# A change to a kernel

A Trainium2 kernel in raw Bass. Each change is traced through the code before it is run; then its result is given, and at the end why.

## The inputs

The reference program's inputs, by name, type and shape:

~~~text
x: float32 [16, 64, 256]
ctx_1024: float32 [16, 1601, 256]
L0_xattn_Wq: float32 [256, 256]
L0_xattn_bq: float32 [256]
L0_xattn_Wk: float32 [256, 256]
L0_xattn_bk: float32 [256]
L0_xattn_Wv: float32 [256, 256]
L0_xattn_bv: float32 [256]
L0_xattn_Wo: float32 [256, 256]
L0_xattn_bo: float32 [256]
L0_xattn_w1: float32 [64, 3]
L0_xattn_b1: float32 [64]
L0_xattn_w2: float32 [64, 64]
L0_xattn_b2: float32 [64]
L0_xattn_w3: float32 [1, 64]
L0_xattn_b3: float32 [1]
L0_attn_ln_g: float32 [256]
L0_attn_ln_b: float32 [256]
L0_attn_mix_w: float32 [256, 1, 3]
L0_attn_mix_b: float32 [256]
L0_attn_Wi: float32 [256, 256]
L0_attn_bi: float32 [256]
L0_attn_Wsin: float32 [256, 64]
L0_attn_bsin: float32 [64]
L0_attn_Wd: float32 [256, 64]
L0_attn_bd: float32 [64]
L0_attn_Wsel: float32 [256, 64]
L0_attn_bsel: float32 [64]
L0_attn_Wso: float32 [64, 256]
L0_attn_bso: float32 [256]
L0_attn_Wg: float32 [256, 256]
L0_attn_bg: float32 [256]
L0_attn_Wout: float32 [256, 256]
L0_attn_bout: float32 [256]
L0_ffn_w_gate: float32 [704, 256]
L0_ffn_w_up: float32 [704, 256]
L0_ffn_w_down: float32 [256, 704]
~~~

## The kernel

This version passes the check below. Parts that the changes do not touch are left out, as marked.

~~~python
from contextlib import ExitStack
import concourse.bass as bass
from concourse import mybir
ALU = mybir.AluOpType
ACT = mybir.ActivationFunctionType
AX = mybir.AxisListType
F32 = mybir.dt.float32
F32R = mybir.dt.float32r
I32 = mybir.dt.int32
P = 128
B = 16
SQ = 64
D = 256
DB = D // P
NTOK = B * SQ
TILES = NTOK // P
H = 16
HD = D // H
SK = 1601
NPAIR = H // 2
PPB = NPAIR // DB
# ... lines 22 to 26 left out
KTILES = (SK + P - 1) // P
KLAST = SK - (KTILES - 1) * P
GW = 4 * P
S1U = NCH * NPAIR
VU = (KTILES + 1) // 2
S2U = VU * PPB
DH = 64
SD = 64
# ... lines 35 to 37 left out
FC = FF // 2
# ... lines 39 to 41 left out
VR = D + D // 2
NKF = 2
LOG_T_MAX = 2.302585092994046
LOG_T_MIN = -LOG_T_MAX
STEPS = S1U
# ... lines 47 to 65 stand in the diff
    COL[_n] = sum(w for _, w in COL.values()), _w
NCOL = sum(w for _, w in COL.values())
NCST = 4
QN = 10
WQ_CALLS = 6
# ... lines 71 to 85 stand in the diff
            "c3g1", "dec", "dec2", "drive", "selh", "zero", "scan", "ss", "gg", "y0", "y1", "zm", "zt", "x2a", "x2",
            "bn4", "ag4", "xn4", "gate0", "up0", "gate1", "up1", "outs"]
TD = {n: i for i, n in enumerate(TD_STEPS)}
TD_N = len(TD_STEPS)
TA_STEPS = ["ht0", "ht1", "xst", "dec", "sel", "u0", "u1", "g0", "g1", "xq", "th0", "th1", "hq0", "hq1"]
TA = {n: i for i, n in enumerate(TA_STEPS)}
TA_N = len(TA_STEPS)
class Slot:
    def __init__(self, it, r, b=None):
        self.it, self.r, self.b = it, r, b
        self.first = 1 if b is None else 0
        self.par = r % 2
        self.tail = b is None or b >= 3
    def lin(self, k, c=0):
        return self.it * (2 * k) + (2 * k * self.first + k * self.r + c)
# ... lines 101 to 112 left out
        return s, (S2_AT.index(at) if at in S2_AT else S2U)
    def td(self, name):
        return self.tile(TD_N, 1 if name is None else TD[name] + 2)
    def ta(self, name):
        return self.tile(TA_N, TA[name] + 1)
    def tl(self, use):
        return self.tile(TL_USES, use + 1)
    def qc(self, call):
        return self.tile(2 * QN, QN * (WQ_CALLS + call + 1))
    def q32(self, off):
        return self.it * 128 + 128 * ((self.r + off) // 2 + 1 + self.first)
    def loads(self, w, off):
        return self.it * (16 * VU) + 16 * (VU * self.first + (VU * (self.r + off) + w) // 2 + 1)
    def context_at(self, step):
        return step in CTX_AT and self.has(*((-1, B - 2) if CTX_AT[step][1] else (0, B - 1)))
    def place(self, w, off):
        return (self.par + off + w) % NKF
    def has(self, lo, hi):
        return self.b is None or lo <= self.b <= hi
    def pj(self, n):
        if self.b is None:
            return self.lin(N_M + N_OLD + N_NEW, N_NEW + N_OLD + N_NEW - (N_M + N_OLD + N_NEW) + n)
        full = N_M + N_OLD + N_NEW
        if self.b == -1:
            return n
        if self.b == 0:
            return N_NEW + n
        if self.b <= B - 1:
            return N_NEW + N_OLD + N_NEW + full * (self.b - 1) + n
        return N_NEW + N_OLD + N_NEW + full * (B - 2) + N_M + N_OLD + n
    def after(self, what):
        return next(use + 1 for _, use, w in self.plan() if w == what)
    def plan(self):
        got = []
        for step, what in PJ_PLAN:
            if what[0] == "m":
                ok = self.has(1, B)
            elif what[-1] == 0:
                ok = self.has(0, B - 1)
            else:
                ok = self.has(-1, B - 2)
            if ok:
                got.append((step, self.pj(len(got)), what))
        return got
def need(eng, sem, value):
    if isinstance(value, int) and value <= 0:
        return
    eng.wait_ge(sem, value)
def run(eng, slot):
    for b in (-1, 0, 1, 2):
        slot(Slot((b - 1) // 2, 1 + (b - 1) % 2, b))
    with eng.bass.Fori(0, B // 2 - 2, engines=(eng.engine,), hint_back_edge=True) as it:
# ... lines 165 to 168 left out
def build(nc, t, q_dram, out):
    ctx = ExitStack()
    with ctx:
        def sb(name, shape, dt=F32):
            return ctx.enter_context(nc.sbuf_tensor(name, shape, dt))
        def ps(name):
            return ctx.enter_context(nc.psum_tensor(name, [P, 512], F32))
        def sem(name):
            return ctx.enter_context(nc.semaphore(name))
        ident = sb("ident", [P, P])
        blockmask = sb("blockmask", [P, 4])
        cst = sb("cst", [P, NCST])
        cols = sb("cols", [P, NCOL])
        bvs = sb("bvs", [P, DB, DB])
        bvp = sb("bvp", [P, DB])
        hmask = sb("hmask", [P, DB, H])
# ... lines 185 to 191 stand in the diff
        wst = sb("wst", [P, 3, DB, SD])
        wso = sb("wso", [SD, D])
        late = sb("late", [P, 2 * FT * D + DB * FF])
        gate_raw, up_raw = (late[:, FT * D * i:FT * D * (i + 1)].rearrange("p (a b) -> p a b", b=D) for i in range(2))
        qt = late[:, 0:DB * NTOK].rearrange("p (a b) -> p a b", b=NTOK)
        down_raw = late[:, 2 * FT * D:2 * FT * D + DB * FF].rearrange("p (a b) -> p a b", b=FF)
        gate_t, up_t = (sb(n, [P, DB, FF]) for n in ("gate_t", "up_t"))
        down_t = sb("down_t", [P, FT, D])
        stage = sb("stage", [P, NKF, DB, 2 * P])
        cr = sb("cr", [P, NKF, 2, DB, 2 * P], F32R)
        kt = [sb(f"kt{i}", [P, DB, SK + 1]) for i in range(2)]
        vt = [sb(f"vt{i}", [P, KTILES * VR]) for i in range(2)]
# ... lines 204 to 212 left out
        sx = sb("sx", [P, DB, P])
        shrow = sb("shrow", [P, DB, P], F32R)
# ... lines 215 to 219 left out
        w1b = pring[:, 3, 0:3 * DH].rearrange("p (a b) -> p a b", b=DH)
# ... lines 221 to 224 left out
        feat = [sb(f"feat{i}", [P, 3, NPAIR]) for i in range(2)]
# ... lines 226 to 229 left out
        hid = sb("hid", [DH, 2, H])
        lt = sb("lt", [P, 3, H])
# ... lines 232 to 258 left out
        pjp = ps("pjp")
        tlp = ps("tlp")
        consts_in = sem("consts_in")
        late_in = sem("late_in")
        xt_in = sem("xt_in")
        ctx_in = [sem(f"ctx_in{i}") for i in range(NKF)]
        ctx_hi, ctx_lo = sem("ctx_hi"), sem("ctx_lo")
        q_out = sem("q_out")
        q_in = [sem(f"q_in{i}") for i in range(2)]
        q_zero = sem("q_zero")
        ht_zero = sem("ht_zero")
        setup = sem("setup")
        setup_act = sem("setup_act")
        setup_pool = sem("setup_pool")
        setup_pe = sem("setup_pe")
# ... lines 274 to 279 stand in the diff
        vt_ones = sem("vt_ones")
        fin_c = sem("fin_c")
        qc = sem("qc")
        tl_full = sem("tl_full")
        wt_full, wt_out = sem("wt_full"), sem("wt_out")
        td = sem("td")
        tg = sem("tg")
        ta = sem("ta")
        out_done = sem("out_done")
        def col(name, k=0, n=P):
            return cols[0:n, COL[name][0] + k:COL[name][0] + k + 1]
# ... lines 291 to 294 left out
        def _(sp):
# ... lines 296 to 303 left out
            sp.dma_start(w1b[:, :, :], t["w1b"]).then_inc(consts_in, 16)
            sp.dma_start(cst[:, :], t["cst"][:, 0:NCST]).then_inc(consts_in, 16)
# ... lines 306 to 310 left out
            bias = t["cols"].rearrange("(n a i e) m -> i a e n m", n=2, a=2, i=2)
            for q in range(8):
# ... lines 313 to 315 left out
                sp.dma_start(wo[rows_, :, :], order[g, i, a, :, :, :]).then_inc(consts_in, 16)
                sp.dma_start(bvs[rows_, :, :], bias[i, a, :, :, lo:lo + DB]).then_inc(consts_in, 16)
            def load_context(w, place, batch):
                lo = 2 * P * w
                n = min(2 * P, SK - lo)
                sp.dma_start(stage[:, place, :, 0:n], t["ctx"][batch, :, lo:lo + n]
                             .rearrange("a (c p) k -> p (a c) k", p=P)).then_inc(ctx_in[place], 16)
# ... lines 323 to 327 left out
            def load_queries(par, start):
                src = q_dram[:, span(start, SQ)].rearrange("(g r d) n -> r d g n", g=DB, d=HD)
                for r in range(2 * PPB):
                    i = r % 2
                    sp.dma_start(qbd[par][HD * r:HD * r + HD, :, SQ * i:SQ * i + SQ], src[r, :, :, :]
                                 ).then_inc(q_in[par], 16)
            sp.wait_ge(q_zero, 1)
            load_queries(0, 0)
            def slot(s):
# ... lines 337 to 359 left out
                if s.b == 2:
                    sp.wait_ge(wt_out, WT_USES)
# ... lines 362 to 365 left out
        def _(pe):
            pe.wait_ge(consts_in, 16 * NCONST)
            banks = [s1p[0], s1p[1], s1p[2], s2p[0]]
            for k in range(4):
                g, half = k % 2, k // 2
                pe.wait_ge(setup, SETUP_LN + 4 * (half + 1))
                for j in range(4):
                    mm = nc.tensor.transpose(banks[k][:, P * j:P * j + P], xn[:, 4 * half + j, P * g:P * g + P],
                                             ident[:, :])
                mm.then_inc(setup_pe, 1)
            for k in range(4):
                g, half = k % 2, k // 2
                pe.wait_ge(setup_act, 4)
                for d in range(DB):
                    mm = nc.tensor.matmul(banks[k][:, :], wq[:, d, P * g:P * g + P],
                                          xnt[:, d, 512 * half:512 * half + 512], start=(d == 0), stop=(d == DB - 1))
                mm.then_inc(setup_pe, 1)
            pe.wait_ge(setup_act, 8)
            pe.wait_ge(setup, SETUP_LN + TILES + 4)
# ... lines 385 to 426 stand in the diff
                lo, w = CH[c]
                if u == 0:
                    need(pe, q_in[s.par], s.q32(0))
                if u == (NCH - 1) * NPAIR:
                    need(pe, ks_ready, s.lin(1, 1))
                was, back = before(u)
                need(pe, s1_exp, s.lin(S1U, was + 1 - S1U * back))
                w += c == NCH - 1
                rows = slice(RT * r, RT * r + RT)
                nc.tensor.matmul(s1p[u % 3][:, 0:w], qbd[s.par][rows, g, :], kt[s.par][rows, g, lo:lo + w],
                                 start=True, stop=True).then_inc(s1_full, 1)
            def unit2(v):
                k = 2 * (v // PPB)
                return k, (v + 2) % PPB, [min(P, SK - P * (k + i)) for i in range(min(2, KTILES - k))]
            def scores2(s, units):
                for v in units:
# ... lines 443 to 449 stand in the diff
                                     shrow[rows, :, :].unsqueeze(1).to_broadcast([RT, n, DB, P]),
                                     start=True, stop=False, skip_group_check=True)
                for i in range(len(unit2(units[0])[2])):
                    for g in range(DB):
                        for v in units:
# ... lines 455 to 458 left out
                            mm = nc.tensor.matmul(s2p[v % 2][0:ms[i], at:at + P],
                                                  kt[1 - s.par][rows, g, lo:lo + ms[i]], q2bd[rows, g, :],
                                                  start=False, stop=True, skip_group_check=True)
                            if i == len(ms) - 1 and g == DB - 1:
                                mm.then_inc(s2_full, 1)
            def values(s, v):
                k, r, ms = unit2(v)
                if v == 0:
                    need(pe, vt_ones, 2)
                    need(pe, fin_c, s.lin(FIN_N, FIN_PV - 2 * FIN_N))
                need(pe, s2_exp, s.lin(S2U, v + 1 - S2U))
                for i in range(len(ms)):
                    for g in range(DB):
                        for j in range(2):
                            q = 2 * g + j
                            at = P * (DB * i + g) + SQ * j
                            mm = nc.tensor.matmul(pvp[32 * q:32 * q + 32, SQ * r:SQ * r + SQ],
                                                  vhead(1 - s.par, k + i, ms[i], g, r, j),
                                                  pring[0:ms[i], v % NPR, at:at + SQ],
# ... lines 478 to 484 stand in the diff
                    raw = (gate_raw, up_raw)[use // 3]
                    pe.wait_ge(qc, QN * (2 * (use // 3) + (1 if use % 3 == 0 else 2)))
                    need(pe, wt_out, use)
                    k = use % 3
                    for d in range(DB):
                        for j in range(2):
                            mm = nc.tensor.transpose(tlp[:, 2 * P * d + P * j:2 * P * d + P * j + P],
                                                     raw[:, 2 * k + j, P * d:P * d + P], ident[:, :])
                else:
                    pe.wait_ge(qc, QN * 6)
                    need(pe, wt_out, use)
                    k = use - 6
                    for j in range(2):
                        m = min(P, FF - P * (2 * k + j))
                        for d in range(DB):
                            mm = nc.tensor.transpose(tlp[0:m, D * j + P * d:D * j + P * d + P],
                                                     down_raw[:, d, P * (2 * k + j):P * (2 * k + j) + m], ident[:, :])
                mm.then_inc(wt_full, 1)
            def tail(s, pos):
                def blocks(w, rhs):
                    for g in range(DB):
                        for d in range(DB):
                            last = nc.tensor.matmul(tlp[:, P * g:P * g + P], w[:, d, P * g:P * g + P], rhs[:, d, :],
                                                    start=(d == 0), stop=(d == DB - 1))
                    return last
                if pos == T_AT["wo"]:
# ... lines 511 to 516 stand in the diff
                elif pos == T_AT["h_t"]:
                    need(pe, td, s.td("h0"))
                    for g in range(DB):
                        mm = nc.tensor.transpose(tlp[:, P * g:P * g + P], h0[:, P * g:P * g + P], ident[:, :])
                elif pos == T_AT["state"]:
                    need(pe, td, s.td("c3g1"))
                    need(pe, ta, s.ta("ht1"))
                    for k in range(3):
                        for d in range(DB):
                            mm = nc.tensor.matmul(tlp[0:SD, P * k:P * k + P], wst[:, k, d, :], mixt[:, d, :],
                                                  start=(d == 0), stop=(d == DB - 1))
                elif pos == T_AT["u"]:
                    need(pe, ta, s.ta("sel"))
                    mm = blocks(wi, mixt)
                elif pos == T_AT["g"]:
                    need(pe, ta, s.ta("u1"))
                    mm = blocks(wg2, mixt)
                elif pos == T_AT["y"]:
                    need(pe, ta, s.ta("g1"))
                    need(pe, td, s.td("ss"))
                    for g in range(DB):
                        mm = nc.tensor.matmul(tlp[:, P * g:P * g + P], wso[:, P * g:P * g + P], sdt[:, 5, :],
                                              start=True, stop=True)
                elif pos == T_AT["out"]:
                    need(pe, td, s.td("zt"))
                    for g in range(DB):
                        mm = nc.tensor.matmul(tlp[:, 0:D], zt[:, g, :], wout[:, g, :], start=(g == 0),
# ... lines 544 to 549 stand in the diff
                    c = 0 if pos == T_AT["gate0"] else 1
                    if c == 0:
                        need(pe, ta, s.ta("xq"))
                    else:
                        need(pe, td, s.td("up0"))
                    for d in range(DB):
                        mm = nc.tensor.matmul(tlp[:, 0:FC], xqt[:, d, :], gate_t[:, d, FC * c:FC * c + FC],
                                              start=(d == 0), stop=(d == DB - 1))
                elif pos in (T_AT["up0"], T_AT["up1"]):
                    c = 0 if pos == T_AT["up0"] else 1
                    need(pe, td, s.td(("gate0", "gate1")[c]))
                    for d in range(DB):
                        mm = nc.tensor.matmul(tlp[:, 0:FC], xqt[:, d, :], up_t[:, d, FC * c:FC * c + FC],
                                              start=(d == 0), stop=(d == DB - 1))
                elif pos in (T_AT["h_t0"], T_AT["h_t1"]):
# ... lines 565 to 569 left out
                    for j in range(4 if c == 0 else 2):
                        k = 4 * c + j
                        m = P if k < FT - 1 else FLAST
                        mm = nc.tensor.transpose(tlp[0:m, P * j:P * j + P], hb[:, P * k:P * k + m], ident[:, :])
                elif pos == T_AT["down"]:
                    need(pe, ta, s.ta("hq1"))
                    for k in range(FT):
                        m = P if k < FT - 1 else FLAST
                        mm = nc.tensor.matmul(tlp[:, 0:D], hqt[0:m, k, :], down_t[0:m, k, :], start=(k == 0),
                                              stop=(k == FT - 1))
                else:
                    return
                mm.then_inc(tl_full, 1)
# ... lines 583 to 590 stand in the diff
                            scores(s, step + 1)
# ... lines 592 to 605 stand in the diff
        @block.scalar
        def _(act):
            banks = [s1p[0], s1p[1], s1p[2], s2p[0]]
            for k in range(4):
                g, half = k % 2, k // 2
                act.wait_ge(setup_pe, k + 1)
                nc.scalar.activation(xnt[:, g, 512 * half:512 * half + 512], banks[k][:, :],
                                     ACT.Identity).then_inc(setup_act, 1)
            act.wait_ge(setup, SETUP_HALVES)
            for k in range(4):
                g, half = k % 2, k // 2
                act.wait_ge(setup_pe, 4 + k + 1)
# ... lines 618 to 634 stand in the diff
                if w == 0:
                    need(act, ks_ready, s.lin(1, 1))
                lo = 2 * P * w
                for g in range(DB):
# ... lines 639 to 644 stand in the diff
                    need(act, pj_full, s.after(("v", VU + w - NKF, 0)) if s.has(0, B) else 0)
                elif ("v", w - NKF, off) in [what for _, _, what in s.plan()]:
                    need(act, pj_full, s.after(("v", w - NKF, off)))
                else:
                    need(act, pj_full, s.prev().after(("v", w - NKF, 1)))
                nc.scalar.activation(cr[:, s.place(w, off), 0, :, :], stage[:, s.place(w, off), :, :],
                                     ACT.Identity).then_inc(ctx_hi, 1)
            def exp1(s, u):
                c, p = u // NPAIR, u % NPAIR
                w = CH[c][1]
                need(act, s1_max, s.lin(S1U, u + 1))
                was, back = before(u)
                need(act, s1_sum, s.lin(S1U, was + 1 - S1U * back))
                nc.scalar.activation(ering[:, u % 3, 0:w], s1p[u % 3][:, 0:w], ACT.Exp,
                                     bias=negm[s.par][:, p, c:c + 1]).then_inc(s1_exp, 1)
# ... lines 660 to 666 left out
            def weights(use):
                act.wait_ge(wt_full, use + 1)
                if use < 6:
                    dst = (gate_t, up_t)[use // 3]
                    lo = 2 * P * (use % 3)
                    w = min(2 * P, FF - lo)
                    nc.scalar.activation(dst[:, :, lo:lo + w],
                                         tlp[:, :].rearrange("p (d n) -> p d n", d=DB)[:, :, 0:w],
                                         ACT.Identity).then_inc(wt_out, 1)
                elif use < 8:
                    k = 2 * (use - 6)
                    nc.scalar.activation(down_t[:, k:k + 2, :].rearrange("p a b -> p (a b)"), tlp[:, :],
                                         ACT.Identity).then_inc(wt_out, 1)
                else:
                    nc.scalar.activation(down_t[:, 4, :], tlp[:, 0:D], ACT.Identity)
                    nc.scalar.activation(down_t[0:FLAST, 5, :], tlp[0:FLAST, D:2 * D],
                                         ACT.Identity).then_inc(wt_out, 1)
            def tail(s, pos):
                if pos == T_AT["h_t"] + 1:
                    need(act, tl_full, s.tl(1))
                    for g in range(DB):
                        nc.scalar.activation(ht[:, g, :, 1:SQ + 1],
                                             tlp[:, P * g:P * g + P].rearrange("p (b n) -> p b n", b=2), ACT.Identity,
                                             bias=col("ln_b", g), scale=col("ln_g", g)).then_inc(ta, 1)
# ... lines 691 to 696 left out
                elif pos == T_AT["u"] + 1:
                    need(act, tl_full, s.tl(3))
                    for g in range(DB):
                        nc.scalar.activation(ut[:, g, :], tlp[:, P * g:P * g + P], ACT.Tanh,
                                             bias=col("bi", g)).then_inc(ta, 1)
                elif pos == T_AT["g"] + 1:
                    need(act, tl_full, s.tl(4))
                    for g in range(DB):
                        nc.scalar.activation(gt[:, g, :], tlp[:, P * g:P * g + P], ACT.Tanh,
                                             bias=halves[:, 2 + g:3 + g], scale=0.5).then_inc(ta, 1)
                elif pos == T_AT["x_t"] + 1:
                    need(act, tl_full, s.tl(7))
                    nc.scalar.activation(xqt[:, :, :].rearrange("p a b -> p (a b)"), tlp[:, 0:D],
                                         ACT.Identity).then_inc(ta, 1)
                elif pos in (T_AT["gate0"] + 1, T_AT["gate1"] + 1):
                    c = 0 if pos == T_AT["gate0"] + 1 else 1
                    need(act, tl_full, s.tl(8 + 2 * c))
                    nc.scalar.activation(th[:, :], tlp[:, 0:FC], ACT.Tanh, scale=0.5).then_inc(ta, 1)
                elif pos == T_AT["h_t0"] + 1:
                    need(act, tl_full, s.tl(12))
                    nc.scalar.activation(hqt[:, 0:4, :].rearrange("p a b -> p (a b)"), tlp[:, :],
                                         ACT.Identity).then_inc(ta, 1)
                elif pos == T_AT["h_t1"] + 1:
                    need(act, tl_full, s.tl(13))
                    nc.scalar.activation(hqt[:, 4, :], tlp[:, 0:P], ACT.Identity)
                    nc.scalar.activation(hqt[0:FLAST, 5, :], tlp[0:FLAST, P:2 * P], ACT.Identity).then_inc(ta, 1)
            def slot(s):
                plan = {step: (use, what) for step, use, what in s.plan()}
                for step in range(STEPS):
                    if s.has(1, B) and step == W_AT:
# ... lines 727 to 733 stand in the diff
                    s_, v = s.second(step, 1)
                    if s_.has(1, B) and v < S2U:
                        exp2(s_, v)
                    s_, u = s.unit(step, 1)
# ... lines 738 to 744 stand in the diff
                        split_context(s, *CTX_AT[step])
                    if s.b in W_SLOT and step - 1 in W_SLOT[s.b]:
                        weights(W_SLOT[s.b][step - 1])
# ... lines 748 to 754 stand in the diff
            nc.gpsimd.memset(powh[:, :], -0.5)
            nc.gpsimd.memset(epst[:, :], EPS).then_inc(setup_pool, 1)
            pool.wait_ge(setup_pool, 1)
            pool.wait_ge(setup, SETUP_MV)
            nc.gpsimd.tensor_tensor(rstd[:, :], mv[:, :, 1], epst[:, :], ALU.add).then_inc(setup_pool, 1)
            pool.wait_ge(setup_pool, 2)
            nc.gpsimd.tensor_tensor(rstd[:, :], rstd[:, :], powh[:, :], ALU.pow).then_inc(setup_pool, 1)
            def slot(s):
                for step in range(STEPS):
                    if s.context_at(step - 1):
                        w, off = CTX_AT[step - 1]
                        need(pool, ctx_hi, s.lin(VU, VU * off + w + 1))
                        c = cr[:, s.place(w, off), :, :, :]
                        nc.gpsimd.tensor_tensor(c[:, 1, :, :], stage[:, s.place(w, off), :, :],
                                                c[:, 0, :, :].bitcast(F32), ALU.subtract).then_inc(ctx_lo, 1)
                    pos = step + STEPS * (s.r - 1)
                    if s.tail and pos in LN_AT:
                        n = LN_AT.index(pos)
                        need(pool, td, s.td(("ag2", "ag3", "ag4")[n]))
                        nc.gpsimd.tensor_tensor(rstd[:, n:n + 1], mv[:, n, 1:2], epst[:, 0:1],
                                                ALU.add).then_inc(tg, 1)
# ... lines 776 to 780 left out
        def _(dve):
            class Chain:
                def __init__(self, sem_, base):
                    self.sem, self.base, self.n = sem_, base, 0
                def __call__(self, ins, wait=True):
                    ins.then_inc(self.sem, 1)
                    self.n += 1
                    if wait:
                        dve.wait_ge(self.sem, self.base + self.n)
            c = Chain(setup, 0)
            nc.vector.memset(idle[:, :], 0.0).then_inc(td, 1)
# ... lines 792 to 813 left out
            for tt in range(TILES):
                c(nc.vector.tensor_scalar(xn[:, tt, :], xs[:, tt, :], mv[:, tt, 0:1], rstd[:, tt:tt + 1], ALU.subtract,
                                          ALU.mult), False)
            for i, w in enumerate((wk, wv)):
                c(nc.vector.tensor_copy(wkv[:, i, 0, :, :], w[:, :, :]))
# ... lines 819 to 827 stand in the diff
                a = qa[:, 0:n].rearrange("p (a b) -> p a b", b=QB)
                m = qm[:, 0:n]
                am, scale, inv = (qs[:, i, 0:nb] for i in range(3))
                def wide(x):
                    return x.unsqueeze(2).to_broadcast([P, nb, QB])
# ... lines 833 to 859 left out
            def weights(call):
                if call == 0:
                    dve.wait_ge(late_in, 16 * NLATE)
                else:
                    dve.wait_ge(qc, QN * call)
                if call < 4:
                    raw = (gate_raw, up_raw)[call // 2]
                    k = 3 * (call % 2)
                    v = raw[:, k:k + 3, :].rearrange("p a b -> p (a b)")
                else:
                    v = down_raw[:, call - 4, :]
                quantize(blocks16(v), v.shape[1] // QB, QN * call)
# ... lines 872 to 883 left out
            def statistics(s, part):
                par = 1 - s.par
# ... lines 886 to 891 left out
                if part == 0:
# ... lines 893 to 901 left out
                    assert c.n == SC_SUMS
                elif part == 1:
                    c = Chain(sc, s.lin(SC_N, SC_SUMS - SC_N))
                    need(dve, w_ready, s.lin(1, 0))
                    need(dve, sc, s.lin(SC_N, SC_SUMS - SC_N))
# ... lines 907 to 909 left out
                    c(nc.vector.tensor_reduce(r8[:, 0, :], es[:, 0, :, :, :], AX.XY, ALU.add), False)
                    c(nc.vector.tensor_tensor(es[:, 1, :, :, :], es[:, 1, :, :, :], twice(st[:, 2, :, :]), ALU.mult))
                    c(nc.vector.tensor_reduce(r8[:, 1, :], es[:, 1, :, :, :], AX.XY, ALU.add), False)
                    c(nc.vector.reciprocal(r8[:, 2, :], r8[:, 0, :]))
# ... lines 914 to 927 stand in the diff
                elif part == 3:
                    c = Chain(sc, s.lin(SC_N, SC_CLIP - SC_N))
                    need(dve, c_ready, s.lin(1, 0))
                    it_ = lt[:, 2, :]
                    c(nc.vector.tensor_tensor(hm[:, :, :], it_.unsqueeze(1).to_broadcast([P, DB, H]),
                                              hmask[:, :, :],
                                              ALU.mult), False)
                    c(nc.vector.tensor_scalar(r8[:, 0, :], lt[:, 2, 0:NPAIR], cst[:, 0:1], None, ALU.mult))
                    c(nc.vector.tensor_reduce(ccol[:, :], hm[:, :, :], AX.X, ALU.add), False)
                    c(nc.vector.scalar_tensor_tensor(out=r8[:, 1, :], in0=lt[:, 2, NPAIR:H], scalar=cst[:, 1:2],
                                                     in1=r8[:, 0, :], op0=ALU.mult, op1=ALU.add))
# ... lines 939 to 946 left out
            def project(s, use, what):
                if what[0] == "v":
                    _, w, off = what
                    need(dve, pj_full, use + 1)
                    n = PPB * min(2, KTILES - 2 * w)
                    m = P if w < VU - 1 else KLAST
                    nc.vector.tensor_copy(
                        vblocks((s.par + off) % 2)[0:m, 4 * PPB * w:4 * PPB * w + 2 * n, :]
                        .rearrange("p (k i) (a e) -> p k i a e", i=2, a=3)[:, :, :, 0::2, :],
                        pjp[0:m, 0:n * 4 * HD].rearrange("p (k a i e) -> p k i a e", a=2, i=2, e=HD)
                        ).then_inc(pj_free, 1)
                elif what[0:2] == ("k", VU - 1):
                    need(dve, pj_free, use + 1)
                    nc.vector.tensor_reduce(kt[(s.par + what[-1]) % 2][:, :, SK], ksum[:, :, :], AX.X,
                                            ALU.add).then_inc(ks_ready, 1)
# ... lines 962 to 982 left out
            def tail(s, pos):
# ... lines 984 to 1009 left out
                elif pos == T_AT["h_t"] + 2:
# ... lines 1011 to 1013 left out
                    for k, tap in enumerate((1, 0, 2)):
                        for g in range(DB):
# ... lines 1016 to 1020 left out
                            else:
                                if g == 0:
                                    dve.wait_ge(td, c.base + c.n)
# ... lines 1024 to 1086 left out
            def slot(s):
# ... lines 1088 to 1091 left out
                for step in range(STEPS):
                    s_, at = s.unit(step, 1)
# ... lines 1094 to 1098 left out
                    s_, u = s.unit(step, 2)
# ... lines 1100 to 1103 left out
                    s_, at = s.unit(step, 2)
# ... lines 1105 to 1113 left out
                if s.b == 2:
                    dve.wait_ge(wt_out, WT_USES)
# ... lines 1116 to 1131 left out
def layout(inputs, np):
    v = {n: np.asarray(a) for n, a in inputs.items()}
    x_, a_ = "L0_xattn_", "L0_attn_"
    def c(a):
        return np.ascontiguousarray(a)
# ... lines 1137 to 1153 left out
    cst = np.concatenate([(p[:, None] // SQ == np.arange(2)), (p[:, None] // HD % 2 == np.arange(2)),
# ... lines 1155 to 1173 left out
~~~

## The check

Each version is built for the chip and then run in the instruction-level simulator with its race detector on. The run must end, and the outputs must be finite and agree with the reference within bounds. A version can fail by a data race, a semaphore race, a deadlock, NaN or inf, wrong values, a read of memory that it has not written, or a refusal by the build. The simulator fills memory that was never written with NaN and refuses most reads of bytes that still belong to an earlier tile.

## Change 1, to the kernel above

~~~diff
--- before.py
+++ after.py
@@ -47,19 +47,20 @@
 HALF = P // 2
 def before(u):
     return (u - 3, 0) if u >= 3 else ((S1U - 3, S1U - 2, S1U - 1)[(u + 1) % 3], 1)
-PJ_PLAN = [(2, ("k", 4, 0)), (4, ("m", 0)), (5.5, ("m", 1)), (7, ("m", 2)), (8, ("v", 4, 0)), (9, ("m", 3)), (10, ("k", 5, 0)),
-           (12, ("v", 5, 0)), (14, ("k", 6, 0)), (15, ("v", 6, 0)), (17, ("k", 0, 1)), (19, ("v", 0, 1)),
-           (21, ("k", 1, 1)), (23, ("v", 1, 1)), (25, ("k", 2, 1)), (27, ("v", 2, 1)), (29, ("k", 3, 1)),
-           (31, ("v", 3, 1))]
+PJ_PLAN = [(2, ("k", 4, 0)), (5, ("v", 4, 0)), (7, ("k", 5, 0)), (9, ("v", 5, 0)), (10, ("m",)), (12, ("k", 6, 0)),
+           (14, ("v", 6, 0)), (17, ("k", 0, 1)), (19, ("v", 0, 1)), (21, ("k", 1, 1)), (23, ("v", 1, 1)),
+           (25, ("k", 2, 1)), (27, ("v", 2, 1)), (29, ("k", 3, 1)), (31, ("v", 3, 1))]
 N_M = sum(w[0] == "m" for _, w in PJ_PLAN)
 N_OLD = sum(w[0] != "m" and w[-1] == 0 for _, w in PJ_PLAN)
 N_NEW = len(PJ_PLAN) - N_M - N_OLD
-CTX_AT = {3: (5, 0), 10: (6, 0), 13: (0, 1), 16: (1, 1), 20: (2, 1), 24: (3, 1), 28: (4, 1)}
+CTX_AT = {3: (5, 0), 7: (6, 0), 10: (0, 1), 15: (1, 1), 20: (2, 1), 24: (3, 1), 28: (4, 1)}
 UNTIL = [(lo + w - 1) // (2 * P) for lo, w in CH]
-S2_AT = [12 + v for v in range(S2U)]
-STATS_AT = [1, 3, 7, 8]
-W_AT, C_AT, GELU_AT = 2, 8, 5
-FIN_AT = [11, 12]
+S2_AT = [14 + v for v in range(S2U)]
+STATS_AT = [1, 3, 7, 9]
+MLP_AT = {4: 0, 5: 1, 6: 2}
+N_MLP = len(MLP_AT)
+W_AT, GELU_AT, C_AT = 2, 5, 8
+FIN_AT = [12, 13]
 COL = {}
 for _n, _w in [("bq", 2), ("bk", 2), ("bv", 2), ("b1", 1), ("b2", 1), ("b3", 1), ("ln_g", 2), ("ln_b", 2),
                ("mix_w", 6), ("mix_b", 2), ("bi", 2), ("bsin", 1), ("bd", 1), ("bsel", 1), ("bso", 2), ("bg", 2)]:
@@ -71,15 +72,15 @@
 WT_USES = 9
 TL_USES = 15
 NCONST, NLATE = 11 + 2 + 16, 8
-SC_DIFF, SC_SUMS, SC_VAR, SC_CLIP, SC_N = 2, 5, 14, 15, 21
+SC_DIFF, SC_SUMS, SC_VAR, SC_CLIP, SC_N = 2, 5, 15, 16, 22
 FIN_PV, FIN_N = 4, 8
 SETUP_HALVES = 6
 SETUP_MV = SETUP_LN = SETUP_HALVES + 2 * TILES
 WQ_SLOT = {0: {6: 0, 12: 1, 18: 2, 24: 3}, 1: {10: 4, 16: 5}}
-W_SLOT = {1: {8: 0, 11: 1, 14: 2, 17: 3, 20: 4, 23: 5}, 2: {8: 6, 11: 7, 14: 8}}
-T_AT = {"wo": 13, "h_t": 19, "state": 22, "u": 24, "g": 26, "y": 28, "out": 30, "x_t": 36, "gate0": 38, "up0": 41,
-        "gate1": 43, "up1": 46, "h_t0": 54, "h_t1": 56, "down": 58}
-LN_AT = [15, 17, 32]
+W_SLOT = {1: {12: 0, 14: 1, 16: 2, 18: 3, 21: 4, 24: 5}, 2: {12: 6, 14: 7, 16: 8}}
+T_AT = {"wo": 15, "h_t": 21, "state": 24, "u": 26, "g": 28, "y": 30, "out": 32, "x_t": 41, "gate0": 43, "up0": 46,
+        "gate1": 48, "up1": 51, "h_t0": 58, "h_t1": 60, "down": 62}
+LN_AT = [17, 19, 34]
 QUANT_AT = {LN_AT[2] + 1: (0, range(0, 3)), LN_AT[2] + 2: (0, range(3, 7)), LN_AT[2] + 3: (0, range(7, 10)),
             **{T_AT["up1"] + 2 + i: (1, range(2 * i, 2 * i + 2)) for i in range(5)}}
 TD_STEPS = ["x1a", "x1", "bn2", "ag2", "xin", "bn3", "base", "ag3", "h0", "c1g0", "c1g1", "c2g0", "c2g1", "c3g0",
@@ -185,7 +186,8 @@
         halves = sb("halves", [P, 8])
         wo = sb("wo", [P, DB, D])
         wkv = sb("wkv", [P, 2, 2, DB, D], F32R)
-        w1m = sb("w1m", [P, 3, 2, DH])
+        w1m = sb("w1m", [P, 3, DH])
+        fm = sb("fm", [P, 3, 2, NPAIR])
         w2s = sb("w2s", [DH, P])
         w3b = sb("w3b", [DH, P])
         wi, wg2, wout = (sb(n, [P, DB, D]) for n in ("wi", "wg2", "wout"))
@@ -274,6 +276,7 @@
         s1_full, s1_max, s1_exp, s1_sum = (sem(n) for n in ("s1_full", "s1_max", "s1_exp", "s1_sum"))
         pj_full, pj_free = sem("pj_full"), sem("pj_free")
         ks_ready = sem("ks_ready")
+        mlp_full, mlp_free = sem("mlp_full"), sem("mlp_free")
         sc = sem("sc")
         w_ready, c_ready = (sem(n) for n in ("w_ready", "c_ready"))
         s2_full, s2_exp, pv_done = (sem(n) for n in ("s2_full", "s2_exp", "pv_done"))
@@ -385,42 +388,48 @@
             def project(s, use, what):
                 need(pe, pj_free, use)
                 if what[0] == "m":
-                    n = what[1]
-                    if n == 0:
-                        need(pe, sc, s.lin(SC_N, SC_VAR - SC_N))
-                        for i in range(2):
-                            for f in range(3):
-                                mm = nc.tensor.matmul(pjp[0:DH, NPAIR * i:NPAIR * i + NPAIR], w1m[:, f, i, :],
-                                                      feat[1 - s.par][:, f, :], start=(f == 0), stop=(f == 2))
-                    elif n == 1:
-                        mm = nc.tensor.matmul(pjp[:, 0:H], w2s[:, :], hid[:, 0, :], start=True, stop=True)
-                    elif n == 2:
-                        mm = nc.tensor.matmul(pjp[:, 0:H], w3b[:, :], hid[:, 1, :], start=True, stop=True)
-                    else:
-                        need(pe, sc, s.lin(SC_N, 0))
-                        for g in range(DB):
-                            mm = nc.tensor.matmul(pjp[:, P * g:P * g + P], sx[:, g, :], ident[:, :], start=True,
-                                                  stop=True)
+                    need(pe, sc, s.lin(SC_N, 0))
+                    for g in range(DB):
+                        mm = nc.tensor.matmul(pjp[:, P * g:P * g + P], sx[:, g, :], ident[:, :], start=True, stop=True)
+                    mm.then_inc(pj_full, 1)
+                    return
+                _, w, off = what
+                need(pe, ctx_lo, s.lin(VU, VU * off + w + 1))
+                parts = [(0, 0, 0), (0, 0, 1), (0, 1, 0), (0, 1, 1), (1, 0, 0), (1, 0, 1)]
+                c = cr[:, s.place(w, off), :, :, :]
+                if what[0] == "k":
+                    n = 2 * P if w < VU - 1 else KLAST + KLAST % 2
+                    for g in range(DB):
+                        for cp, wp, d in parts:
+                            mm = nc.tensor.matmul(pjp[:, 2 * P * g:2 * P * g + n], wkv[:, 0, wp, d, P * g:P * g + P],
+                                                  c[:, cp, d, 0:n], start=(cp + wp + d == 0),
+                                                  stop=((cp, d) == (1, 1)))
                 else:
-                    _, w, off = what
-                    need(pe, ctx_lo, s.lin(VU, VU * off + w + 1))
-                    parts = [(0, 0, 0), (0, 0, 1), (0, 1, 0), (0, 1, 1), (1, 0, 0), (1, 0, 1)]
-                    c = cr[:, s.place(w, off), :, :, :]
-                    if what[0] == "k":
-                        n = 2 * P if w < VU - 1 else KLAST + KLAST % 2
-                        for g in range(DB):
-                            for cp, wp, d in parts:
-                                mm = nc.tensor.matmul(pjp[:, 2 * P * g:2 * P * g + n], wkv[:, 0, wp, d, P * g:P * g + P],
-                                                      c[:, cp, d, 0:n], start=(cp + wp + d == 0),
-                                                      stop=((cp, d) == (1, 1)))
-                    else:
-                        for j in range(min(2, KTILES - 2 * w)):
-                            m = P if 2 * w + j < KTILES - 1 else KLAST
-                            for cp, wp, d in parts:
-                                mm = nc.tensor.matmul(pjp[0:m, D * j:D * j + D], c[:, cp, d, P * j:P * j + m],
-                                                      wkv[:, 1, wp, d, :], start=(cp + wp + d == 0),
-                                                      stop=((cp, d) == (1, 1)))
+                    for j in range(min(2, KTILES - 2 * w)):
+                        m = P if 2 * w + j < KTILES - 1 else KLAST
+                        for cp, wp, d in parts:
+                            mm = nc.tensor.matmul(pjp[0:m, D * j:D * j + D], c[:, cp, d, P * j:P * j + m],
+                                                  wkv[:, 1, wp, d, :], start=(cp + wp + d == 0),
+                                                  stop=((cp, d) == (1, 1)))
                 mm.then_inc(pj_full, 1)
+            def temperature(s, n):
+                need(pe, mlp_free, s.lin(N_MLP, n - N_MLP))
+                if n == 0:
+                    need(pe, sc, s.lin(SC_N, SC_VAR - SC_N))
+                    if s.tail:
+                        need(pe, td, s.td(None if s.r == 1 else "x2a"))
+                    if s.has(3, 3):
+                        pe.wait_ge(wt_out, WT_USES)
+                    if s.b == 2:
+                        pe.wait_ge(wt_out, len(W_SLOT[1]))
+                    for f in range(3):
+                        mm = nc.tensor.matmul(tlp[0:DH, 0:H], w1m[:, f, :], fm[:, f, :, :].rearrange("p i h -> p (i h)"),
+                                              start=(f == 0), stop=(f == 2))
+                elif n == 1:
+                    mm = nc.tensor.matmul(tlp[:, 0:H], w2s[:, :], hid[:, 0, :], start=True, stop=True)
+                else:
+                    mm = nc.tensor.matmul(tlp[:, 0:H], w3b[:, :], hid[:, 1, :], start=True, stop=True)
+                mm.then_inc(mlp_full, 1)
             def scores(s, u):
                 c, p = u // NPAIR, u % NPAIR
                 g, r = p // PPB, p % PPB
@@ -443,7 +452,7 @@
                     k, r, ms = unit2(v)
                     rows = slice(RT * r, RT * r + RT)
                     if v == 0:
-                        need(pe, pj_free, s.after(("m", 3)))
+                        need(pe, pj_free, s.after(("m",)))
                     need(pe, s2_exp, s.lin(S2U, v - 1 - S2U))
                     n = len(ms)
                     nc.tensor.matmul(s2p[v % 2][0:ms[0], 0:DB * P * n], ones_r[rows, 0:ms[0]],
@@ -478,7 +487,8 @@
                                                   start=(v == 0 and i == 0), stop=(k + i == KTILES - 1),
                                                   skip_group_check=True)
                 mm.then_inc(pv_done, 1)
-            def weights(use):
+            def weights(s, use):
+                pe.wait_ge(mlp_free, s.lin(N_MLP, 0))
                 if use == 0:
                     pe.wait_ge(late_in, 16 * NLATE)
                 if use < 6:
@@ -511,6 +521,8 @@
                     need(pe, fin_c, s.lin(FIN_N, -FIN_N))
                     pe.wait_ge(wt_out, WT_USES)
                     need(pe, td, s.td(None))
+                    if s.has(1, B):
+                        need(pe, mlp_free, s.lin(N_MLP, 0))
                     for g in range(DB):
                         mm = nc.tensor.matmul(tlp[:, 0:D], attnt[:, g, :], wo[:, g, :], start=(g == 0),
                                               stop=(g == DB - 1))
@@ -544,6 +556,8 @@
                                               stop=(g == DB - 1))
                 elif pos == T_AT["x_t"]:
                     need(pe, qc, s.qc(0))
+                    if s.has(1, B):
+                        need(pe, mlp_free, s.lin(N_MLP, 0))
                     for g in range(DB):
                         mm = nc.tensor.transpose(tlp[:, P * g:P * g + P], xn4[:, P * g:P * g + P], ident[:, :])
                 elif pos in (T_AT["gate0"], T_AT["gate1"]):
@@ -583,8 +597,6 @@
             def slot(s):
                 plan = {step: (use, what) for step, use, what in s.plan()}
                 for step in range(STEPS):
-                    if step - 0.5 in plan:
-                        project(s, *plan[step - 0.5])
                     if step % 2 == 0:
                         if s.has(0, B - 1):
                             scores(s, step)
@@ -592,14 +604,18 @@
                         s_, v = s.second(step, 0)
                         if s_.has(1, B) and v < S2U:
                             scores2(s_, (v, v + 1))
+                        if step in MLP_AT and s.has(1, B):
+                            temperature(s, MLP_AT[step])
                         s_, v = s.second(step, 2)
                         if s_.has(1, B) and v < S2U:
                             values(s_, v)
                             values(s_, v + 1)
                     if step in plan:
                         project(s, *plan[step])
+                    if step % 2 == 1 and step in MLP_AT and s.has(1, B):
+                        temperature(s, MLP_AT[step])
                     if s.b in W_SLOT and step in W_SLOT[s.b]:
-                        weights(W_SLOT[s.b][step])
+                        weights(s, W_SLOT[s.b][step])
                     if s.tail:
                         tail(s, step + STEPS * (s.r - 1))
             run(pe, slot)
@@ -618,17 +634,12 @@
                 nc.scalar.activation(qt[:, g, 512 * half:512 * half + 512], banks[k][:, :], ACT.Identity,
                                      bias=halves[:, 4 + g:5 + g], scale=0.25).then_inc(setup_act, 1)
             def project(s, use, what):
-                if what[0] == "v" or what == ("m", 2):
+                if what[0] == "v":
                     return
                 need(act, pj_full, use + 1)
-                if what == ("m", 3):
+                if what[0] == "m":
                     nc.scalar.activation(shrow[:, :, :].rearrange("p a b -> p (a b)"), pjp[:, 0:DB * P],
                                          ACT.Identity).then_inc(pj_free, 1)
-                    return
-                if what[0] == "m":
-                    n = what[1]
-                    nc.scalar.activation(hid[:, n, :], pjp[0:DH, 0:H], ACT.Gelu,
-                                         bias=col("b1" if n == 0 else "b2", 0, DH)).then_inc(pj_free, 1)
                     return
                 _, w, off = what
                 m = 2 * P if w < VU - 1 else KLAST
@@ -639,6 +650,10 @@
                     mm = nc.scalar.activation(kt[(s.par + off) % 2][:, g, lo:lo + m], pjp[:, 2 * P * g:2 * P * g + m],
                                               ACT.Identity, bias=col("bk", g), accum_out=ksum[:, g, w:w + 1])
                 mm.then_inc(pj_free, 1)
+            def gelu(s, n):
+                need(act, mlp_full, s.lin(N_MLP, n + 1 - N_MLP))
+                nc.scalar.activation(hid[:, n, :], tlp[0:DH, 0:H], ACT.Gelu,
+                                     bias=col("b1" if n == 0 else "b2", 0, DH)).then_inc(mlp_free, 1)
             def split_context(s, w, off):
                 need(act, ctx_in[s.place(w, off)], s.loads(w, off))
                 if w < NKF:
@@ -727,7 +742,7 @@
                         need(act, sc, s.lin(SC_N, SC_DIFF - SC_N))
                         nc.scalar.activation(st[:, 1, :, :], st[:, 0, :, :], ACT.Exp).then_inc(w_ready, 1)
                     if s.has(1, B) and step == GELU_AT + 1:
-                        project(s, *plan[GELU_AT + 0.5])
+                        gelu(s, 1)
                     if s.has(1, B) and step == C_AT:
                         need(act, sc, s.lin(SC_N, SC_CLIP - SC_N))
                         nc.scalar.activation(lt[:, 2, :], lt[:, 1, :], ACT.Exp, scale=-1.0).then_inc(c_ready, 1)
@@ -738,7 +753,7 @@
                     if s_.has(0, B - 1):
                         exp1(s_, u)
                     s_, at = s.unit(step, 1)
-                    uses = {step_: (use, what) for step_, use, what in s_.plan() if what[0] == "k" or what == ("m", 3)}
+                    uses = {step_: (use, what) for step_, use, what in s_.plan() if what[0] in ("k", "m")}
                     if at in uses:
                         project(s_, *uses[at])
                     if s.context_at(step):
@@ -748,7 +763,7 @@
                     if s.tail:
                         tail(s, step + STEPS * (s.r - 1))
                     if s.has(1, B) and step == GELU_AT:
-                        project(s, *plan[GELU_AT - 1])
+                        gelu(s, 0)
             run(act, slot)
         @block.gpsimd
         def _(pool):
@@ -819,9 +834,7 @@
                 c(nc.vector.tensor_tensor(wkv[:, i, 1, :, :], w[:, :, :], wkv[:, i, 0, :, :].bitcast(F32),
                                           ALU.subtract), False)
             for f, k in enumerate((1.0 / (SQ * SK), -1.0 / SQ, 1.0 / SQ)):
-                for i in range(2):
-                    c(nc.vector.tensor_scalar(w1m[:, f, i, :], w1b[:, f, :], cst[:, i:i + 1], k, ALU.mult, ALU.mult),
-                      False)
+                c(nc.vector.tensor_scalar(w1m[:, f, :], w1b[:, f, :], k, None, ALU.mult), False)
             dve.wait_ge(setup, c.n)
             def quantize(v, nb, idx, ops=range(QN)):
                 n = nb * QB
@@ -914,14 +927,16 @@
                     c(nc.vector.tensor_tensor(r8[:, 3, :], r8[:, 2, :], r8[:, 2, :], ALU.mult))
                     c(nc.vector.tensor_tensor(r8[:, 4, :], r8[:, 1, :], r8[:, 3, :], ALU.mult))
                     c(nc.vector.tensor_scalar(f[:, 2, :], r8[:, 4, :], 1.0 / (SK - 1), -1.0 / (SK * (SK - 1)),
-                                              ALU.mult, ALU.add), False)
+                                              ALU.mult, ALU.add))
+                    c(nc.vector.tensor_tensor(fm[:, :, :, :], f[:, :, :].unsqueeze(2).to_broadcast([P, 3, 2, NPAIR]),
+                                              cst[:, 0:2].unsqueeze(1).unsqueeze(3).to_broadcast([P, 3, 2, NPAIR]),
+                                              ALU.mult), False)
                     assert SC_SUMS + c.n == SC_VAR
                 elif part == 2:
-                    use = s.after(("m", 2)) - 1
-                    need(dve, pj_full, use + 1)
-                    nc.vector.tensor_scalar(lt[:, 0, :], pjp[:, 0:H], col("b3"), LOG_T_MAX, ALU.add,
-                                            ALU.min).then_inc(pj_free, 1)
-                    need(dve, pj_free, use + 1)
+                    need(dve, mlp_full, s.lin(N_MLP, 3 - N_MLP))
+                    nc.vector.tensor_scalar(lt[:, 0, :], tlp[:, 0:H], col("b3"), LOG_T_MAX, ALU.add,
+                                            ALU.min).then_inc(mlp_free, 1)
+                    need(dve, mlp_free, s.lin(N_MLP, 3 - N_MLP))
                     c = Chain(sc, s.lin(SC_N, SC_VAR - SC_N))
                     c(nc.vector.tensor_scalar(lt[:, 1, :], lt[:, 0, :], LOG_T_MIN, None, ALU.max), False)
                     assert SC_VAR + c.n == SC_CLIP
~~~

### Trace

1. The hunks, in order.
 - PJ_PLAN: four "m" entries become one ("m",) at 10, and the k/v steps move. CTX_AT, S2_AT (14+v), STATS_AT, C_AT and FIN_AT move. MLP_AT {4:0, 5:1, 6:2} is new, with N_MLP=3.
 - SC_VAR/SC_CLIP/SC_N rise by one. W_SLOT, T_AT and LN_AT are later.
 - `w1m` loses its i dimension; `fm` [P,3,2,8] is new.
 - Semaphores `mlp_full` and `mlp_free` are new.
 - PE: the MLP moves from `pjp` to `tlp` in `temperature`. `weights`, "wo" and "x_t" gain `mlp_free` waits. The half-step call goes.
 - ACT: `gelu` reads `tlp`. The setup writes three `w1m` blocks.
 - DVE: part 1 writes `fm`; part 2 reads `tlp`.

2. Counts in the sc chain. Part 1 gains one instruction (`fm`), so 14, 15, 21 become 15, 16, 22. Part 2 still adds one. The asserts agree with the printed additions.

3. Is `fm` legal and complete? The f[:,2] write now waits, and `Chain` waits for base+n, so every earlier sc increment has landed before `fm` is formed. The old PE matmul read `feat` behind SC_VAR, so that count covers the feature writers; the writers of f[:,0] and f[:,1] are left out. That is three free dimensions, and the Trainium skill's scalar-operand page describes the two-tensor layout as three 3-D patterns. `cst` columns 0 and 1 are the partition-half masks formerly multiplied into `w1m`, so the sum over partitions is the same. Column i*8+h matches the old `NPAIR*i` placement.

4. Is `fm` overwritten while PE reads it? One buffer: DVE writes it at step 3 of slot b, and PE read it at step 4 of slot b-1. Part 2 of slot b-1 has `need(dve, mlp_full, s.lin(N_MLP, 3 - N_MLP))` before DVE moves on, which covers the n=0 matmuls. Closed.

5. Semaphore values. For b=1, lin(3,c)=3+c, so n=0,1,2 wait for `mlp_free` 0,1,2; for b=2, 3,4,5. gelu 0 waits `mlp_full` 1 and gives `mlp_free` 1; PE n=1 then gives full 2, gelu 1 free 2, PE n=2 full 3, DVE free 3. ACT and DVE both increment `mlp_free`, but each increment depends on the preceding one, so no wait can be met by a different increment. For b=16 the values reach 48.

6. Does `tlp` lose someone's data on entry to n=0? For b=1 nothing has used it; weight uses start at step 12. For b=2, `wt_out` 6 covers uses 0 to 5 of slot 1. For b=3, `wt_out` 9 and td(None) apply. With b=None, has(3,3) is true and the wait is already met. At r=1 the preceding use is "down" (position 62); td(None) is the same value "wo" relied on as the end of the preceding tile. At r=2 the preceding use is "out" at position 32, step 0, and the wait is td "x2a". The instruction that evacuates "out" is left out; the step after "zt" is named x2a, and nothing printed contradicts that it reads `tlp`.

7. And on exit? Weights wait lin(3,0): 3 in slot 1, 6 in slot 2. "wo" (step 15, r=1) and "x_t" (position 41, step 9, r=2) wait for all three. Other tail uses come behind one of these: "out" in step 0 has no MLP between it and "y". `temperature` increments `mlp_full`, so TL_USES=15 still counts only the tail. Bank collisions are a real error per the Trainium skill's PSUM page; these waits keep PE, ACT and DVE apart on the bank.

8. Deadlock around steps 4 to 7? PE step 4 n=0 needs DVE part 1 at step 3, which needs ACT `w_ready` at step 2. gelu 0 ends ACT step 5; ACT before it needs exp1(4), scores issued at PE step 4, and exp2(22), also from PE step 4. PE step 5 does ("v",4,0), then n=1 after gelu 0. gelu 1 opens ACT step 6. PE step 6 first issues scores 6 and 7, which need exp1 of units 3 and 4, and scores2 24 and 25, which need exp2(23) in ACT step 6; that needs only PE step 4 and gelu 1. Then n=2. DVE part 2 at step 7 follows; ACT C at 8, part 3 at 9, PE "m" at 10. No cycle.

9. `kt` is chased: scores2 of slot s reads kt[1-par] while k(w,1) overwrites it. scores2 units 2,3 go at step 16 and k0 at 17; units 6,7 at 20, k1 at 21; 10,11 at 24, k2 at 25; 14,15 at 28, k3 at 29. In the next slot units 18,19 go at step 0, k4 at 2; 22,23 at 4, k5 at 7; 26,27 at 8, k6 at 12. ACT writes only after `pj_full` of that projection, and the Trainium skill's TensorE page says matmuls complete in program order. Closed.

10. `vt` likewise, values two steps behind: units 2,3 at 18 and v0 at 19; 6,7 at 22 and v1 at 23; 10,11 at 26 and v2 at 27; 14,15 at 30 and v3 at 31; 18,19 at step 2 and v4 at 5; 22,23 at 6 and v5 at 9; 26,27 at 10 and v6 at 14. All precede. `shrow`: "m" at PE step 10 follows the last scores2 at step 8.

11. `cr`: split (6,0) at 7 needs v4 (PE step 5); (0,1) at 10 needs v5 (9); (1,1) at 15 needs v6 (14); (2,1) at 20 needs v0 (19). `pj` counts follow plan length: b=3 gives a base of N_NEW+N_OLD+N_NEW+2*full both ways.

12. Tail end: "down" at 62 leaves 63 as the last step. A consumer at down+2 would never run. The DVE line is left out; LN_AT sits two after "wo" and two after "out", which suggests direct DVE reads at +1, that is 63. QUANT_AT ends at 57, before h_t0 at 58. FIN at 12 follows values 26,27 at step 10.

13. Other places: `w1m` shrinks by 768 bytes against 192 for `fm`. `setup` waits use c.n, and the removed instructions come after the constants other engines wait on. The unused `plan` on ACT does no harm.

14. No fault follows from the printed lines. The riskiest new access is n=0 writing `tlp` at step 4 of an r=2 slot, closed by `s.td(None if s.r == 1 else "x2a")` provided x2a evacuates "out". Forecast: it passes.

Verdict before the run: it passes the check (chance of passing: 83 in 100).

### Result

The version passed the check. It also gave the right result on a Trainium2 chip.

## Why change 1 passed

A near version deadlocked:

~~~text
DeadlockException: Deadlock detected!
simulate(): machine quiescent with 13 timeline(s) still parked — deadlock:
  Core 0: PE waits for ACT, ACT waits for PE.
  The program has branches, so an instruction said to be still to come may never run.
  Core 0: PE is stuck at I-3304 (Matmult, kernel.py:553): mlp_free (Sem124) is 15 and must be >= 16. ACT I-5894 (Activation, kernel.py:642) adds 1 on each pass of its loop, and ACT is stuck in that loop at I-6397; 15 more instructions would add to it.
[cut]
~~~

From that version to this one (the hunks that bear on the fault; 5 others are left out):

~~~diff
--- before.py
+++ after.py
@@ -48,16 +48,17 @@
 def before(u):
     return (u - 3, 0) if u >= 3 else ((S1U - 3, S1U - 2, S1U - 1)[(u + 1) % 3], 1)
-PJ_PLAN = [(2, ("k", 4, 0)), (5, ("v", 4, 0)), (7, ("k", 5, 0)), (9, ("v", 5, 0)), (12, ("k", 6, 0)),
+PJ_PLAN = [(2, ("k", 4, 0)), (5, ("v", 4, 0)), (7, ("k", 5, 0)), (9, ("v", 5, 0)), (10, ("m",)), (12, ("k", 6, 0)),
            (14, ("v", 6, 0)), (17, ("k", 0, 1)), (19, ("v", 0, 1)), (21, ("k", 1, 1)), (23, ("v", 1, 1)),
            (25, ("k", 2, 1)), (27, ("v", 2, 1)), (29, ("k", 3, 1)), (31, ("v", 3, 1))]
-N_OLD = sum(w[-1] == 0 for _, w in PJ_PLAN)
-N_NEW = len(PJ_PLAN) - N_OLD
+N_M = sum(w[0] == "m" for _, w in PJ_PLAN)
+N_OLD = sum(w[0] != "m" and w[-1] == 0 for _, w in PJ_PLAN)
+N_NEW = len(PJ_PLAN) - N_M - N_OLD
 CTX_AT = {3: (5, 0), 7: (6, 0), 10: (0, 1), 15: (1, 1), 20: (2, 1), 24: (3, 1), 28: (4, 1)}
 UNTIL = [(lo + w - 1) // (2 * P) for lo, w in CH]
 S2_AT = [14 + v for v in range(S2U)]
 STATS_AT = [1, 3, 7, 9]
-MLP_AT = {4: 0, 5: 1, 6: 2, 10: 3}
+MLP_AT = {4: 0, 5: 1, 6: 2}
 N_MLP = len(MLP_AT)
-W_AT, GELU_AT, C_AT, SHIFT_AT = 2, 5, 8, 11
+W_AT, GELU_AT, C_AT = 2, 5, 8
 FIN_AT = [12, 13]
 COL = {}
@@ -381,4 +388,10 @@
             def project(s, use, what):
                 need(pe, pj_free, use)
+                if what[0] == "m":
+                    need(pe, sc, s.lin(SC_N, 0))
+                    for g in range(DB):
+                        mm = nc.tensor.matmul(pjp[:, P * g:P * g + P], sx[:, g, :], ident[:, :], start=True, stop=True)
+                    mm.then_inc(pj_full, 1)
+                    return
                 _, w, off = what
                 need(pe, ctx_lo, s.lin(VU, VU * off + w + 1))
@@ -415,10 +428,6 @@
                 elif n == 1:
                     mm = nc.tensor.matmul(tlp[:, 0:H], w2s[:, :], hid[:, 0, :], start=True, stop=True)
-                elif n == 2:
+                else:
                     mm = nc.tensor.matmul(tlp[:, 0:H], w3b[:, :], hid[:, 1, :], start=True, stop=True)
-                else:
-                    need(pe, sc, s.lin(SC_N, 0))
-                    for g in range(DB):
-                        mm = nc.tensor.matmul(tlp[:, P * g:P * g + P], sx[:, g, :], ident[:, :], start=True, stop=True)
                 mm.then_inc(mlp_full, 1)
             def scores(s, u):
@@ -752,8 +765,4 @@
                     if s.has(1, B) and step == GELU_AT:
                         gelu(s, 0)
-                    if s.has(1, B) and step == SHIFT_AT:
-                        need(act, mlp_full, s.lin(N_MLP, 0))
-                        nc.scalar.activation(shrow[:, :, :].rearrange("p a b -> p (a b)"), tlp[:, 0:DB * P],
-                                             ACT.Identity).then_inc(mlp_free, 1)
             run(act, slot)
         @block.gpsimd
~~~

The place that could most easily have broken is the new wait at "x_t": `need(pe, mlp_free, s.lin(N_MLP, 0))`. It asks for every MLP increment of the current slot. "x_t" is position 41, which is step 9 of an r=2 slot. In this version `MLP_AT = {4: 0, 5: 1, 6: 2}`, so PE has issued all three MLP matmul groups by step 6. The shift is the `("m",)` entry at 10, on `pjp`, counted by `pj_full` and `pj_free`. At b=4 the wait is 12, and nothing it needs lies behind it on PE.

The near version had `MLP_AT = {4: 0, 5: 1, 6: 2, 10: 3}`, so N_MLP was 4 and the same wait at b=4 was 16. Three slots give 12, and n=0, 1, 2 bring 15, the value in the message. The sixteenth comes from ACT's `shrow` copy, after PE's n=3 at step 10, behind the blocked transpose at step 9. The stuck Matmult is thus an "x_t" transpose: the diff offsets put that line at 553 of the near version. The ACT line 642 is likewise `gelu`. The exact ACT wait is not printed.

The deciding rule comes from the code: PE issues its steps in program order, so a wait must not need a later PE step.

The trace in hindsight. The forecast was right. Step 7 decided it: "x_t" waits for "all three", and step 8 has n=2 at PE step 6, before step 9. The trace did not join the two: its cycle check in step 8 leaves the tail waits out, and step 14 names the n=0 write as riskiest instead. The recount covers the semaphore values, the `kt`, `vt` and `cr` orders, the `pj` base and the byte counts. One item of step 1 is false: `C_AT` does not move, because the tuple is only reordered and gives 8 before and after; no later step rests on it. Step 6 rested on the left-out reader of "out", step 12 on the left-out reader of "down", and step 3 partly on left-out feature writers; the passing run settles these for the checker.

To carry over. When a bank moves to a new counted semaphore and a wait asks for the whole slot's count, compare the step of that wait with the step of the last producer on the same in-order engine. A producer issued later on that engine makes the wait unmeetable.
